# Attention and Mamba layers, each followed by a routed mixture of experts

A Trainium2 kernel in Tile, and a series of changes to it. Each change is traced through the code, then its result is given.

The kernel takes 16 sequences of 512 tokens through an attention layer, a Mamba layer and four passes of a top-2 mixture of eight experts, in groups of up to five sequences. Each mixture scatters normalized rows from the GPSIMD queue into a DRAM `slots` tile sorted by expert, and `blocks` then walks it in blocks of 256 rows: SP loads the expert's packed weights and the rows, TensorE does both products, and ScalarE applies the GELU between them. A generator-based task loop decides the order in which the code of the sequences is traced. At the end `arrange` replays the traced instructions through a timing model and adds NoSync edges that fix one order per engine. Semaphores, tile slots and waits on data are drawn by the framework from the accesses themselves.

## The inputs

The reference program's inputs, by name, type and shape:

~~~text
L0_attn_x: float32 [16, 512, 128]
L0_attn_WQ: float32 [128, 128]
L0_attn_WK: float32 [128, 128]
L0_attn_WV: float32 [128, 128]
L0_ffn_Wg: float32 [128, 8]
L0_ffn_bg: float32 [8]
L0_ffn_W1: float32 [8, 128, 512]
L0_ffn_b1: float32 [8, 512]
L0_ffn_W2: float32 [8, 512, 128]
L0_ffn_b2: float32 [8, 128]
L1_attn_W_in: float32 [512, 128]
L1_attn_conv_w1: float32 [256, 4]
L1_attn_conv_b1: float32 [256]
L1_attn_conv_w2: float32 [256, 4]
L1_attn_conv_b2: float32 [256]
L1_attn_conv_gates: float32 [2]
L1_attn_W_x: float32 [96, 256]
L1_attn_W_dt: float32 [256, 64]
L1_attn_b_dt: float32 [256]
L1_attn_A_log: float32 [256, 16]
L1_attn_D_param: float32 [256]
L1_attn_W_out: float32 [128, 256]
L1_ffn_gate_w: float32 [128, 8]
L1_ffn_w1: float32 [8, 128, 512]
L1_ffn_b1: float32 [8, 512]
L1_ffn_w2: float32 [8, 512, 128]
L1_ffn_b2: float32 [8, 128]
L1_ffn_gamma: float32 [128]
L1_ffn_beta: float32 [128]
~~~

## The kernel

This version passes the check below. Parts that the changes do not touch are left out, as marked.

~~~python
import heapq
import itertools
import math
from contextlib import ExitStack
import concourse.bass as bass
import concourse.tile as tile
from concourse import mybir
from concourse._compat import with_exitstack
from concourse.masks import make_identity
F32 = mybir.dt.float32
I32 = mybir.dt.int32
AF = mybir.ActivationFunctionType
ALU = mybir.AluOpType
AX = mybir.AxisListType
PSUM = bass.MemoryType.PSUM
P = 128
NB, SEQ, D = 16, 512, 128
NT = SEQ // P
NTT = NB * NT
T = NB * SEQ
E, TOPK = 8, 2
F = 512
NF = F // P
CAP = int(math.ceil(1.2 * T * TOPK / E))
DI, NH = 256, 2
NS = 16
RANK = 64
NCH = 2
PAD = 6
EPS = 1e-5
HIDDEN = -1e30
LEAST = -1e29
NBG = 5
NTG = NBG * NT
BS = 256
LBS = 8
NJ = BS // P
WIDE = F + NF * D + NF + D
def n_blocks(nb):
    return nb * SEQ * TOPK // BS + E - 1
NBLK = n_blocks(NBG)
GROUPS = ((4, 4, 4, 4), (2, 4, 5, 5), (2, 4, 5, 5), (5, 5, 4, 2))
NSLOTS = 4
LAG = 2
LOOK = 40
SWITCH = 300
END = object()
class Op:
    def __init__(self, i):
        self.members = [i]
        self.engine = i.engine
        self.pre, self.post = set(), []
        self.tiles = []
SET_OF = {AF.Gelu_apprx_tanh: 0, AF.Gelu: 1, AF.Exp: 2, AF.Silu: 3, AF.Ln: 4}
def arrange(tc):
    EngineType = mybir.EngineType
    PE, DVE, ACT, POOL, SP = (
        EngineType.PE, EngineType.DVE, EngineType.Activation, EngineType.Pool, EngineType.SP,
    )
    def size(ap):
        return math.prod(n for _, n in ap[1:])
    def accesses(i):
        for side, writes in ((i.ins, False), (i.outs, True)):
            for a in side:
                if hasattr(a, "bass_ap"):
                    yield a, writes
    ops, unit = [], None
    for i in tc.nc.cur_f.blocks[-1].instructions:
        if type(i).__name__ == "BassTilePoolBoundary":
            continue
        if i.engine == SP and unit is not None:
            unit.members.append(i)
            if type(i).__name__ == "InstDMACopy":
                unit = None
            continue
        op = Op(i)
        ops.append(op)
        if type(i).__name__ == "InstTensorLoad":
            unit = op
    def reach(a, dram):
        b = a.bass_ap
        if a.dynamic_ap_info is not None or not isinstance(b.offset, int):
            return 0, 1 << 40
        ap = [tuple(s) for s in b.ap]
        at = b.offset
        if not dram:
            at %= max(ap[0][0], 1)
            ap = ap[1:]
        return at, at + 1 + sum(s * (n - 1) for s, n in ap)
    past = {}
    tiles = {t.name: t for t in tc.tiles}
    for n, op in enumerate(ops):
        for i in op.members:
            for a, writes in accesses(i):
                name = a.bass_ap.tensor.name
                t = tiles.get(name)
                dram = t is None or t.space == bass.MemoryType.DRAM
                lo, hi = reach(a, dram) if dram or t.space != PSUM else (0, 1)
                mine = past.setdefault(name, [])
                for m, engine, wrote, start, end in mine:
                    free = writes and wrote and engine == op.engine == POOL and name.startswith("slots")
                    if (writes or wrote) and lo < end and start < hi and m != n and not free:
                        op.pre.add(m)
                mine.append((n, op.engine, writes, lo, hi))
                if t is not None and t not in op.tiles:
                    op.tiles.append(t)
    for n, op in enumerate(ops):
        for m in op.pre:
            ops[m].post.append(n)
    def cost(op):
        i = op.members[-1]
        kind = type(i).__name__
        if not hasattr(i.outs[0], "bass_ap"):
            return 0.05, 0.05
        out = i.outs[0].ap
        if kind == "InstDMACopy":
            return {POOL: 1.25, SP: 0.37, ACT: 0.2}[op.engine] + 0.9 * (len(op.members) > 1), None
        n = size(out)
        if op.engine == PE:
            width = max(n, P) * 0.00084
            return (width + 0.002) * (1 if i.is_transpose else 2), width + 0.17
        if kind == "InstTensorReduce":
            n = size(i.ins[0].ap)
        if op.engine == DVE:
            if getattr(i, "is_tensor_tensor_scan", False):
                n *= 2
            elif n >= 1024:
                n *= 1.15
            return 0.07 + n / 960, 0.15 + n / 960
        if op.engine == ACT:
            return 0.14 + n * 0.0009, 0.24 + n * 0.0009
        return 0.2 + n * 0.0021, 0.25 + n * 0.0021
    SIGNAL = 0.04
    queue, slot, users = {}, {}, {}
    for op in ops:
        for t in op.tiles:
            if t.name not in slot:
                q = queue.setdefault(t.tag, [])
                slot[t.name] = len(q)
                q.append(t)
            users[t.name] = users.get(t.name, 0) + 1
    free = {tag: [0.0] * q[0].tag_meta.bufs for tag, q in queue.items()}
    given = dict.fromkeys(queue, 0)
    held = set()
    gone = {}
    clock = dict.fromkeys((PE, DVE, ACT, POOL, SP), 0.0)
    coming = {e: [] for e in clock}
    ready = {e: [] for e in clock}
    count = [len(op.pre) for op in ops]
    when = [0.0] * len(ops)
    order = {e: [] for e in clock}
    for n, op in enumerate(ops):
        if not op.pre:
            heapq.heappush(coming[op.engine], (0.0, n))
    dma, table = 0.0, None
    lanes = {True: [0.0] * 8, False: [0.0] * 8}
    beat, busy, full = 0, {}, True
    BEAT = 3.4133
    def slot_time(op):
        at = 0.0
        for t in op.tiles:
            if t.name not in held:
                if slot[t.name] != given[t.tag] or not free[t.tag]:
                    return None
                at = max(at, free[t.tag][0])
        return at
    def pick(e):
        now = clock[e]
        while coming[e] and coming[e][0][0] <= now:
            heapq.heappush(ready[e], heapq.heappop(coming[e])[1])
        aside, best, other = [], None, None
        while ready[e] and len(aside) < LOOK:
            n = ready[e][0]
            if other is not None and n > other + SWITCH:
                break
            at = slot_time(ops[n])
            if at is not None and at <= now:
                s = SET_OF.get(getattr(ops[n].members[0], "func", None), table)
                if e != ACT or s == table:
                    best = now, n
                    break
                if other is None:
                    other = n
                aside.append(heapq.heappop(ready[e]))
                continue
            aside.append(heapq.heappop(ready[e]))
            if at is not None:
                best = min(best, (at, n)) if best else (at, n)
        for n in aside:
            heapq.heappush(ready[e], n)
        if other is not None and (best is None or best[0] > now):
            best = now, other
        if (best is None or best[0] > now) and coming[e]:
            at, n = coming[e][0]
            s = slot_time(ops[n])
            if best is None or at < best[0]:
                best = (at, n if s is not None and s <= at else None)
        return best
    left = len(ops)
    while left:
        found = [(p[0], e) for e in clock if (p := pick(e)) is not None]
        at, e = min(found, key=lambda f: f[0])
        n = pick(e)[1]
        if n is None:
            clock[e] = at
            continue
        op = ops[n]
        if n in ready[e]:
            ready[e].remove(n)
            heapq.heapify(ready[e])
        else:
            coming[e].remove((at, n))
            heapq.heapify(coming[e])
        for t in op.tiles:
            if t.name not in held:
                heapq.heappop(free[t.tag])
                held.add(t.name)
                given[t.tag] += 1
        i = op.members[-1]
        start = max(at, clock[e])
        took, whole = cost(op)
        if whole is None:
            start = max(start, lanes[e == POOL].pop(0))
            a = i.ins[0].ap if i.outs[0].dynamic_ap_info is not None else i.outs[0].ap
            dma = max(dma, start + took + 0.1) + math.prod(s[1] for s in a) * 4 / 300e3
            end = dma + 1.4
            lanes[e == POOL].append(end)
        else:
            if e == ACT and (s := SET_OF.get(getattr(i, "func", None), table)) != table:
                start, table = start + 1.3, s
            if e == PE:
                while beat < int(start / BEAT):
                    share = busy.pop(beat, 0.0) / BEAT
                    full = share >= 0.5 if full else share > 0.8
                    beat += 1
                extra = whole - took / (1 if i.is_transpose else 2)
                took *= 1 if full else 2
                b = int(start / BEAT)
                busy[b] = busy.get(b, 0.0) + took
                whole = took + extra
            end = start + whole
        clock[e] = start + took
        order[e].append(op)
        left -= 1
        for m in op.post:
            count[m] -= 1
            when[m] = max(when[m], end + SIGNAL if ops[m].engine != e or whole is None else clock[e])
            if not count[m]:
                heapq.heappush(coming[ops[m].engine], (when[m], m))
        for t in op.tiles:
            users[t.name] -= 1
            gone[t.name] = max(gone.get(t.name, 0.0), end + SIGNAL)
            if not users[t.name]:
                heapq.heappush(free[t.tag], gone[t.name])
    behind = mybir.DependencyInfo(mybir.DependencyClass.NoSync, mybir.DependencyReason.SCHED_ONLY)
    for line in order.values():
        line = [i for op in line for i in op.members]
        for a, b in zip(line, line[1:]):
            tc.add_manual_dep(b, a.name, behind, reason="the order of the list schedule")
@with_exitstack
def macaron_kernel(ctx: ExitStack, tc: tile.TileContext, a: dict, out: bass.AP):
    nc = tc.nc
    def pool(name, bufs, **kw):
        return ctx.enter_context(tc.tile_pool(name=name, bufs=bufs, **kw))
# ... lines 265 to 267 left out
    xn_p = pool("xn", 2)
    xT_p = pool("xT", 3)
    lg_p = pool("lg", 5)
    route_p = pool("route", 1)
# ... lines 272 to 275 left out
    s_p = pool("scan", 5)
    dram = pool("dram", 2, space=bass.MemoryType.DRAM)
    ps_h = pool("ps_h", 1, space=PSUM)
    ps_b = pool("ps_b", 1, space=PSUM)
    ps_t = pool("ps_t", 1, space=PSUM)
    ps_s = pool("ps_s", 1, space=PSUM)
    ps_a = pool("ps_a", 2, space=PSUM)
    ident = const.tile([P, P], F32, name="ident")
    make_identity(nc, ident)
    x = []
    for b in range(NB):
        xb = xpool.tile([P, NT, D], F32, name=f"x_{b}")
        nc.sync.dma_start(out=xb, in_=a["L0_attn_x"][b].rearrange("(j p) d -> p j d", p=P))
        x.append(xb)
    def load(name, src, shape):
        t = const.tile(shape, F32, name=name)
        nc.scalar.dma_start(out=t, in_=src)
        return t
# ... lines 294 to 301 left out
    wc = [const.tile([P, NH, 4, P], F32, name=f"wc{i}") for i in range(2)]
# ... lines 303 to 310 left out
    rev = const.tile([P, E], F32, name="rev")
    for e in range(E):
        nc.gpsimd.memset(rev[:, e : e + 1], float(E - e))
    ones = const.tile([P, P], F32, name="ones")
    nc.gpsimd.memset(ones, 1.0)
    tril = const.tile([P, P], F32, name="tril")
    nc.gpsimd.affine_select(
        out=tril, in_=ones, compare_op=ALU.is_ge, fill=0.0, base=0, pattern=[[-1, P]],
        channel_multiplier=1,
    )
    upper = const.tile([P, P], F32, name="upper")
    nc.gpsimd.affine_select(
        out=upper, in_=ones, compare_op=ALU.is_gt, fill=0.0, base=0, pattern=[[1, P]],
        channel_multiplier=-1,
    )
    restart = const.tile([P, E, TOPK, NTG], F32, name="restart")
    nc.gpsimd.memset(restart, 1.0)
    nc.gpsimd.memset(restart[:, :, 0, 0:1], 0.0)
    blk_i = const.tile([P, NBLK], I32, name="blk_i")
    nc.gpsimd.iota(blk_i, pattern=[[1, NBLK]], base=0, channel_multiplier=0)
    blk = const.tile([P, NBLK], F32, name="blk")
    nc.vector.tensor_copy(blk, blk_i)
    empty = const.tile([P, 1, D], F32, name="empty")
    nc.gpsimd.memset(empty, 0.0)
    slots = []
    for g in range(NSLOTS):
        t = dram.tile([NBLK * BS, D], F32, name=f"slots_{g}", bufs=1)
        nc.gpsimd.dma_start(
            out=t.rearrange("(j p) d -> p j d", p=P), in_=empty.to_broadcast([P, NBLK * NJ, D])
        )
        slots.append(t)
    packed = []
    for pre, names in (("L0_ffn_", ("W1", "W2", "b1", "b2")), ("L1_ffn_", ("w1", "w2", "b1", "b2"))):
        t = dram.tile([P, E, WIDE], F32, name=f"packed_{pre}", bufs=1)
        w1d, w2d, b1d, b2d = (a[pre + n] for n in names)
        at = 0
        for src in (w1d, w2d.rearrange("p e f d -> p e (f d)"), b1d, b2d.unsqueeze(0).to_broadcast([P, E, D])):
            n = src.shape[2]
            nc.sync.dma_start(out=t[:, :, at : at + n], in_=src)
            at += n
        packed.append(t)
    def mamba_constants():
        nc.scalar.activation(am, am, AF.Exp)
        nc.vector.tensor_scalar(am, am, -1.0, None, ALU.mult)
        for i, t in enumerate(cw):
            for h in range(NH):
                diag = m_p.tile([P, 4, P], F32, name="diag", tag="cv0")
                for k in range(4):
                    nc.vector.tensor_scalar(diag[:, k, :], ident, t[:, h, k : k + 1], None, ALU.mult)
                pt = ps_t.tile([P, 4, P], F32, name="ps_t")
                nc.tensor.matmul(
                    pt.rearrange("p k d -> p (k d)"), ones, diag.rearrange("p k d -> p (k d)"),
                    start=True, stop=True,
                )
                nc.vector.tensor_tensor(
                    wc[i][:, h], pt,
                    win[:, h * P : (h + 1) * P].unsqueeze(1).to_broadcast([P, 4, P]), ALU.mult,
                )
        gm = small.tile([P, 1], F32, name="gm")
        nc.vector.tensor_reduce(gm, gates, AX.X, ALU.max)
        nc.vector.tensor_scalar(gates, gates, gm, None, ALU.subtract)
        nc.scalar.activation(gates, gates, AF.Exp)
        nc.vector.tensor_reduce(gm, gates, AX.X, ALU.add)
        nc.vector.reciprocal(gm, gm)
        nc.vector.tensor_scalar(gates, gates, gm, None, ALU.mult)
    def moments(xb):
        stat = small.tile([P, NT, 6], F32, name="stat")
        mv = small.tile([P, NT, 2], F32, name="mv")
        for j in range(NT):
            nc.vector.bn_stats(stat[:, j, :], xb[:, j, :])
        for j in range(NT):
            nc.vector.bn_aggr(mv[:, j, :], stat[:, j, :])
        return mv[:, :, 0], mv[:, :, 1]
    def rsqrt(v, n):
        h = small.tile([P, n], I32, name="guess")
        nc.vector.tensor_scalar(h, v.bitcast(I32), 1, None, ALU.logical_shift_right)
        nc.vector.tensor_scalar(h, h, -1.0, float(0x5F3759DF), ALU.mult, ALU.add)
        y = h.bitcast(F32)
        t = small.tile([P, n], F32, name="newton")
        for i in range(3):
            nc.vector.scalar_tensor_tensor(t, v, -0.5, y, ALU.mult, ALU.mult)
            nc.vector.tensor_tensor(t, t, y, ALU.mult)
            nc.vector.scalar_tensor_tensor(y if i < 2 else v, t, 1.5, y, ALU.add, ALU.mult)
    def scaled(xb, scale, off):
        xn = xn_p.tile([P, NT, D], F32, name="xn")
        for j in range(NT):
            nc.scalar.activation(
                xn[:, j, :], xb[:, j, :], AF.Identity, bias=off[:, j : j + 1], scale=scale[:, j : j + 1]
            )
        return xn
    def normalized(xb):
        mean, var = moments(xb)
        rs = small.tile([P, NT], F32, name="rs")
        nc.vector.tensor_scalar(rs, var, EPS, None, ALU.add)
        rsqrt(rs, NT)
        off = small.tile([P, NT], F32, name="off")
        nc.vector.scalar_tensor_tensor(off, mean, -1.0, rs, ALU.mult, ALU.mult)
        return scaled(xb, rs, off)
    def transpose(src, psum):
        for j in range(NT):
            nc.tensor.transpose(psum[:, j * P : (j + 1) * P], src[:, j, :], ident)
    def bc(v, n):
        return v.unsqueeze(2).to_broadcast([P, n, E])
    def route(lg, n):
        def tile_(name, shape, pool=route_p, **kw):
            return pool.tile([P, NTG, *shape[2:]], F32, name=name, **kw)[:, :n]
# ... lines 417 to 448 left out
    def moe(layer, members, n_call):
# ... lines 450 to 453 left out
        def front(b):
            if st["lg"] is None:
                st["lg"] = lg_p.tile([P, NTG, E], F32, name="lg", bufs=3)
# ... lines 457 to 459 left out
            q = small.tile([P, 2, NT], F32, name="q", bufs=NB + 2)
            off = small.tile([P, 2, NT], F32, name="off2", bufs=NB + 2)
# ... lines 462 to 469 left out
            pt = ps_t.tile([P, SEQ], F32, name="ps_t")
            transpose(xn, pt)
            xT = xT_p.tile([D, PAD + SEQ], F32, name="xT")[:, :SEQ]
# ... lines 473 to 477 left out
            pg = ps_t.tile([P, NT, E], F32, name="ps_t")
# ... lines 479 to 490 left out
        def routes():
            weight, chosen = route(st["lg"][:, :n], n)
            whole = lg_p.tile([P, TOPK, NTG], I32, name="whole")
            expert_of = lg_p.tile([P, NBLK], I32, name="expert_of")
            tot = route_p.tile([P, E, TOPK, NTG], F32, name="tot")
            run = route_p.tile([P, E, TOPK, NTG], F32, name="run")
            if n < NTG:
                nc.vector.memset(tot[:, :, :, n:], 0.0)
            for k, c in enumerate(chosen):
                pt = ps_t.tile([P, NTG, E], F32, name="ps_t")[:, :n]
# ... lines 501 to 506 left out
            count = lg_p.tile([P, TOPK, E], F32, name="count")
            nc.vector.tensor_copy(count, run[:, :, :, NTG - 1].rearrange("p e k -> p k e"))
            nb = route_p.tile([P, E], F32, name="nb")
            nc.vector.tensor_scalar(nb, count[:, TOPK - 1, :], float(BS - 1), None, ALU.add)
            ni = route_p.tile([P, E], I32, name="ni")
# ... lines 512 to 514 left out
            upto = route_p.tile([P, E], F32, name="upto")
            nc.vector.tensor_tensor_scan(upto, ones[:, :E], nb, 0.0, ALU.mult, ALU.add)
            first = lg_p.tile([P, E], F32, name="first")
            nc.vector.tensor_tensor(first, upto, nb, ALU.subtract)
            nc.vector.tensor_scalar(first, first, float(BS), None, ALU.mult)
            past = route_p.tile([P, NBLK, E], F32, name="past")
# ... lines 521 to 524 left out
            eo = route_p.tile([P, NBLK], F32, name="eo")
# ... lines 526 to 532 left out
            slot = lg_p.tile([P, TOPK, NTG], F32, name="slot")
            for k, c in enumerate(chosen):
                pt = ps_t.tile([P, NTG, E], F32, name="ps_t")[:, :n]
                nc.tensor.matmul(pt, upper, c, start=True, stop=True)
                pos = route_p.tile([P, NTG, E], F32, name="pos")[:, :n]
# ... lines 538 to 547 left out
        def scatter(b):
            q, off = st[b]
            key = f"scatter_{n_call}"
            for j in range(NT):
                i = tile_at(b, j)
                row = bl_p.tile([P, D], F32, name="row", bufs=6)
# ... lines 554 to 557 left out
                for k in range(TOPK):
                    ins = nc.gpsimd.indirect_dma_start(
                        out=dst,
                        out_offset=bass.IndirectOffsetOnAxis(ap=st["whole"][:, k, i : i + 1], axis=0),
                        in_=row,
                        in_offset=None,
                    )
                    tc.declare_no_dep(ins.ins, group=key, reason="each choice has a slot of its own")
                    tc.add_to_no_dep_group(key, ins.ins)
                yield
        def second_product(hT, w2b, b2b, rows):
            py = ps_b.tile([P, NJ, D], F32, name="ps_b")
            for j in range(NJ):
                for f in range(NF):
                    nc.tensor.matmul(
                        py[:, j, :], hT[:, f, j * P : (j + 1) * P], w2b[:, f, :],
                        start=f == 0, stop=f == NF - 1,
                    )
            yo = bl_p.tile([P, NJ, D], F32, name="yo", bufs=4)
            nc.vector.tensor_tensor(yo, py, b2b.unsqueeze(1).to_broadcast([P, NJ, D]), ALU.add)
            return rows, yo
        def store(rows, yo):
            nc.scalar.dma_start(out=st["results"][rows, :].rearrange("(j p) d -> p j d", p=P), in_=yo)
        def blocks():
            act = AF.Gelu_apprx_tanh if layer == 0 else AF.Gelu
            st["results"] = dram.tile([NBLK * BS, D], F32, name="results", bufs=8)
            def fetch(i):
                e = nc.sync.value_load(st["expert_of"][0:1, i : i + 1], min_val=0, max_val=E - 1)
                wb = we_p.tile([P, WIDE], F32, name="wb")
                nc.sync.dma_start(
                    out=wb, in_=packed[layer][:, bass.ds(e, 1), :].rearrange("p o f -> p (o f)")
                )
                xs = bl_p.tile([P, NJ, D], F32, name="xs", bufs=3)
                nc.sync.dma_start(
                    out=xs,
                    in_=dst[i * BS : (i + 1) * BS, :].rearrange("(j p) d -> p j d", p=P),
                )
                w1b, wb = wb[:, :F], wb[:, F:]
                w2b = wb[:, : NF * D].rearrange("p (f d) -> p f d", f=NF)
                b1b, b2b = wb[:, NF * D : NF * D + NF], wb[:, NF * D + NF :]
                return w1b, w2b, b1b, b2b, xs
            def turned(xs):
                pt = ps_b.tile([P, BS], F32, name="ps_b")
                for j in range(NJ):
                    nc.tensor.transpose(pt[:, j * P : (j + 1) * P], xs[:, j, :], ident)
                xT = bl_p.tile([D, BS], F32, name="bl_xT")
                if layer == 0:
                    nc.vector.tensor_copy(xT, pt)
                else:
                    nc.scalar.activation(xT, pt, AF.Identity, bias=beta, scale=gamma)
                return xT
            held, ahead = None, fetch(0)
            unstored = None
            xT = turned(ahead[-1])
            for i in range(nblk):
                w1b, w2b, b1b, b2b, _ = ahead
                hT = bl_p.tile([P, NF, BS], F32, name="hT")
                ph = ps_h.tile([P, NF, BS], F32, name="ps_h")
                nxt = None
                for f in range(NF):
                    nc.tensor.matmul(
                        ph[:, f, :], w1b[:, f * P : (f + 1) * P], xT, start=True, stop=True
                    )
                    if f == NF // 2 - 1 and i + 1 < nblk:
                        ahead = fetch(i + 1)
                        nxt = turned(ahead[-1])
                xT = nxt
                def gelu(f):
                    return nc.scalar.activation(hT[:, f, :], ph[:, f, :], act, bias=b1b[:, f : f + 1])
                for f in range(NF):
                    gelu(f)
                if unstored is not None:
                    store(*unstored)
                    unstored = None
                if held is not None:
                    unstored = second_product(*held)
                held = hT, w2b, b2b, slice(i * BS, (i + 1) * BS)
                if i == nblk - 1:
                    store(*unstored)
                    store(*second_product(*held))
                yield
        def back(b):
# ... lines 640 to 644 left out
            def combine(j, k, gt):
                i = tile_at(b, j)
                xj = x[b][:, j, :]
                if layer == 1 and k == 0:
                    nc.vector.tensor_scalar(
                        xj, xj, q[:, 0, j : j + 1], off[:, 0, j : j + 1], ALU.mult, ALU.add
                    )
                nc.vector.scalar_tensor_tensor(
                    xj, gt, st["weight"][k][:, i : i + 1], xj, ALU.mult, ALU.add
                )
            for j in range(NT):
                i = tile_at(b, j)
                for k in range(TOPK):
                    gt = bl_p.tile([P, D], F32, name="gt", bufs=6)
# ... lines 659 to 677 left out
    def capacity(sts):
        for k in range(TOPK):
            for g, st in enumerate(sts):
                ahead = route_p.tile([P, E], F32, name="ahead")
# ... lines 682 to 689 left out
                pos = route_p.tile([P, NTG, E], F32, name="pos")[:, :n]
# ... lines 691 to 693 left out
                place = route_p.tile([P, NTG], F32, name="place")[:, :n]
# ... lines 695 to 698 left out
    def attention(b):
        scale = D ** -0.5
        xn = normalized(x[b])
        pt = ps_a.tile([P, SEQ], F32, name="ps_a")
        transpose(xn, pt)
        xT = xT_p.tile([D, PAD + SEQ], F32, name="xT")[:, :SEQ]
# ... lines 705 to 707 left out
        both = m_p.tile([P, 2, SEQ], F32, name="a_qk", tag=f"cv{b % 2}")
        for i, n in enumerate("qk"):
            pq = ps_a.tile([P, SEQ], F32, name="ps_a")
# ... lines 711 to 715 left out
        pv = ps_s.tile([P, NT, D], F32, name="ps_s1")
        for j in range(NT):
            nc.tensor.matmul(pv[:, j, :], xT[:, j * P : (j + 1) * P], wa["v"], start=True, stop=True)
        v = m_p.tile([P, NH, SEQ], F32, name="a_v", tag="dx", bufs=2)[:, 0, :].rearrange(
# ... lines 720 to 723 left out
        for i in range(NT):
            n = (i + 1) * P
            s = ps_a.tile([P, SEQ], F32, name="ps_a")
            nc.tensor.matmul(s[:, :n], q[:, i * P : n], k[:, :n], start=True, stop=True)
            nc.vector.tensor_tensor(s[:, i * P : n], s[:, i * P : n], tril, ALU.mult)
            m = m_p.tile([P, NH, SEQ], F32, name="a_m", tag="zs", bufs=3)[:, 0, :]
            nc.vector.tensor_scalar(m[:, :n], s[:, :n], 0.0, HIDDEN, ALU.is_equal, ALU.mult)
            nc.vector.tensor_tensor(m[:, :n], m[:, :n], s[:, :n], ALU.add)
            g = small.tile([P, 1], F32, name="a_g")
            nc.vector.tensor_reduce(g, m[:, :n], AX.X, ALU.max)
            nc.vector.tensor_scalar(g, g, LEAST, -scale, ALU.max, ALU.mult)
            pr = m_p.tile([P, NH, SEQ], F32, name="a_p", tag="xc", bufs=3)[:, 0, :]
            z = small.tile([P, 1], F32, name="a_z")
            nc.scalar.activation(pr[:, :n], m[:, :n], AF.Exp, bias=g, scale=scale, accum_out=z)
            nc.vector.reciprocal(z, z)
            pp = ps_s.tile([P, SEQ], F32, name="ps_s0")
            for j in range(i + 1):
                nc.tensor.transpose(pp[:, j * P : (j + 1) * P], pr[:, j * P : (j + 1) * P], ident)
            pT = m_p.tile([P, NH, SEQ], F32, name="a_pT", tag="dl", bufs=2)[:, 0, :]
            nc.scalar.copy(pT[:, :n], pp[:, :n])
            po = ps_s.tile([P, SEQ], F32, name="ps_s1")[:, :D]
# ... lines 745 to 750 left out
    def mamba(b):
        st = {}
        def before():
            xn = normalized(x[b])
            pt = ps_t.tile([P, SEQ], F32, name="ps_t")
            transpose(xn, pt)
            xT = xT_p.tile([D, PAD + SEQ], F32, name="xT")
            nc.vector.memset(xT[:, :PAD], 0.0)
            nc.scalar.copy(xT[:, PAD:], pt)
            yield
            zs = m_p.tile([P, NH, SEQ], F32, name="zs", bufs=3)
            for h in range(NH):
                ph = ps_t.tile([P, SEQ], F32, name="ps_t")
                nc.tensor.matmul(
                    ph, win[:, DI + h * P : DI + (h + 1) * P], xT[:, PAD:], start=True, stop=True
                )
                nc.scalar.copy(zs[:, h, :], ph)
                yield
            xc = m_p.tile([P, NH, SEQ], F32, name="xc", bufs=3)
            cv = [m_p.tile([P, NH, SEQ], F32, name=f"cv{i}") for i in range(2)]
            for h in range(NH):
                for i, dil in enumerate((1, 2)):
                    ph = ps_t.tile([P, SEQ], F32, name="ps_t")
                    for k in range(4):
                        at = PAD - dil * (3 - k)
                        nc.tensor.matmul(
                            ph, wc[i][:, h, k, :], xT[:, at : at + SEQ], start=k == 0, stop=k == 3
                        )
                    nc.scalar.activation(
                        cv[i][:, h, :], ph, AF.Identity, bias=cb[i][:, h : h + 1]
                    )
                    yield
            nc.scalar.activation(cv[1], cv[1], AF.Silu)
            nc.scalar.activation(cv[0], cv[0], AF.Silu)
            nc.scalar.activation(zs, zs, AF.Silu)
            nc.vector.tensor_scalar(xc, cv[0], gates[:, 0:1], None, ALU.mult)
            nc.vector.scalar_tensor_tensor(xc, cv[1], gates[:, 1:2], xc, ALU.mult, ALU.add)
            st.update(zs=zs, xc=xc)
            yield
        def delta():
            xc = st["xc"]
            both = m_p.tile([RANK + 2 * NS, SEQ], F32, name="both")
            ph = ps_t.tile([P, SEQ], F32, name="ps_t")
            for h in range(NH):
                nc.tensor.matmul(
                    ph[: RANK + 2 * NS, :], wx[:, h, :], xc[:, h, :], start=h == 0, stop=h == NH - 1
                )
            nc.scalar.copy(both, ph[: RANK + 2 * NS, :])
            rows = dram.tile([2, NS, SEQ], F32, name="rows", bufs=3)
            nc.sync.dma_start(out=rows.rearrange("c n s -> (c n) s"), in_=both[RANK:, :])
            dl = m_p.tile([P, NH, SEQ], F32, name="dl", bufs=2)
            ex = m_p.tile([P, NH, SEQ], F32, name="ex", tag="cv0")
            tmp = m_p.tile([P, NH, SEQ], F32, name="tmp", tag="cv1")
            for h in range(NH):
                ph = ps_t.tile([P, SEQ], F32, name="ps_t")
                nc.tensor.matmul(
                    ph, wdt[:, h * P : (h + 1) * P], both[:RANK, :], start=True, stop=True
                )
                nc.scalar.activation(dl[:, h, :], ph, AF.Relu, bias=bdt[:, h : h + 1])
                nc.scalar.activation(ex[:, h, :], ph, AF.Abs, bias=bdt[:, h : h + 1])
            yield
            nc.scalar.activation(ex, ex, AF.Exp, scale=-1.0)
# ... lines 813 to 819 left out
            dx = m_p.tile([P, NH, SEQ], F32, name="dx", bufs=2)
# ... lines 821 to 823 left out
        def states():
            zs, xc, dl, dx, rows = (st[n] for n in ("zs", "xc", "dl", "dx", "rows"))
            py = []
            for g in range(NS // NCH):
                bc = []
                for n, name in enumerate(("B", "C")):
                    t = bc_p.tile([P, NCH, SEQ], F32, name=name, bufs=2 + n)
# ... lines 831 to 837 left out
                for h in range(NH):
                    u = s_p.tile([P, NCH, SEQ], F32, name="u")
# ... lines 840 to 842 left out
                    for i in range(NCH):
                        n = g * NCH + i
                        da = ps_a.tile([P, SEQ], F32, name="ps_a")
# ... lines 846 to 852 left out
                    def later(g=g, h=h, u=u):
                        if not py:
                            for n in range(NH):
                                py.append(ps_s.tile([P, SEQ], F32, name=f"ps_s{n}"))
                        for i in range(NCH):
                            nc.tensor.matmul(
                                py[h],
                                ident,
                                u[:, i, :],
                                start=g == 0 and i == 0,
                                stop=g == NS // NCH - 1 and i == NCH - 1,
                            )
                    yield later
            def end():
# ... lines 867 to 872 left out
                po = ps_t.tile([P, NT, D], F32, name="ps_t")
# ... lines 874 to 885 left out
    PE, DVE, ACT, POOL = range(4)
    PACE = 100
    WINDOW = 1.0
    def split(sizes):
        ends = list(itertools.accumulate(sizes))
        return [range(end - size, end) for size, end in zip(sizes, ends)]
# ... lines 892 to 895 left out
    def of(n, b):
        return next(g for g, m in enumerate(moes[n]) if b in m["members"])
    def steps(gen, *costs):
        costs = iter(costs)
        cost = None
        for _ in gen:
            cost = next(costs, cost)
            yield cost
    def call(fn, *cost):
        fn()
        yield cost
    def scatters(m):
        for b in m["members"]:
            for _ in m["scatter"](b):
                yield 0, 0, 0, 3.2, 3.2
    FRONT = ((1, 3.5, 3, 0, 9), (1, 0.3, 0, 0, 3))
    ATTENTION = ((1, 3.2, 3, 0, 9), (3, 0, 2.5, 0, 5), (2, 2.5, 2.2, 0, 3.5))
    START = ((1, 3.2, 3, 0, 9), (1, 0, 0.6, 0, 1), (1, 0, 0.6, 0, 1), *[(4, 0, 0.7, 0, 4)] * 4, (0, 3.2, 4.6, 0, 8))
    DELTA = ((4, 0, 3.6, 0, 10), (0, 2, 2.4, 0, 5), (0, 2.4, 2.4, 0, 5), (0, 1.3, 0, 0, 2))
    def back(n, b):
        yield from steps(moes[n][of(n, b)]["back"](b), *[(0, 1.2, 0, 2.6, 2.6)] * NT, (0, 0, 0, 0, 3), (0, 1, 0, 0, 2))
        if n == 3:
            nc.sync.dma_start(out=out[b].rearrange("(j p) d -> p j d", p=P), in_=x[b])
            yield 0, 0, 0, 0, 0
    parts = [mamba(b) for b in range(NB)]
    pending = []
    def states(b):
# ... lines 923 to 928 left out
        last = pending.pop()
        def end():
            last()
            st["end"]()
            tasks["end", b]["done"] = max(clock) + 8
        pending.append(end)
    def flush():
        while pending:
            pending.pop(0)()
        yield 2, 6, 0, 0, 10
    tasks = {}
    def task(name, gen, engine, rank, after=(), lock=None):
        tasks[name] = {
            "gen": gen, "engine": engine, "rank": rank, "after": list(after), "lock": lock,
            "ready": 0.0, "done": None,
        }
    EARLY = -1e4
# ... lines 946 to 993 left out
    task(("flush",), flush(), DVE, NB * PACE, [("states", NB - 1)])
    clock = [0.0] * 4
    left = [name for name in tasks if name[0] != "end"]
    owner = {}
    while left:
        ready = []
        for name in left:
            t = tasks[name]
            ends = [tasks[o]["done"] for o in t["after"]]
            if None not in ends and owner.get(t["lock"], name) == name:
                ready.append((max([clock[t["engine"]], t["ready"], *ends]), t["rank"], name))
        first = min(ready)[0]
        at, _, name = min((r for r in ready if r[0] <= first + WINDOW), key=lambda r: (r[1], r[0]))
        t = tasks[name]
        cost = next(t["gen"], None)
        if cost is None:
            t["done"] = max(at, t["ready"])
            left.remove(name)
            owner.pop(t["lock"], None)
            continue
        if t["lock"]:
            owner[t["lock"]] = name
        for e, c in enumerate(cost[:4]):
            if c:
                clock[e] = max(clock[e], at) + c
        t["ready"] = max([at + cost[4]] + [clock[e] for e in range(4) if cost[e]])
    arrange(tc)
def kernel(**inputs):
    import concourse.bacc as bacc
    import numpy as np
    from concourse.bass_utils import run_bass_kernel_spmd
    def turned(w):
        return w.T
    def halves(w):
        return np.moveaxis(w.reshape(NH, P, *w.shape[1:]), 0, 1)
    layout = {
        "L0_attn_WQ": turned,
        "L0_attn_WK": turned,
        "L0_attn_WV": turned,
        "L0_ffn_bg": lambda w: w.reshape(1, E),
        "L1_attn_W_in": turned,
        "L1_attn_conv_gates": lambda w: w.reshape(1, 2),
        "L1_attn_W_x": lambda w: halves(w.T),
        "L1_attn_W_dt": turned,
        "L1_attn_W_out": lambda w: halves(w.T),
        "L1_ffn_gamma": lambda w: w.reshape(D, 1),
        "L1_ffn_beta": lambda w: w.reshape(D, 1),
    }
    for n in ("conv_w1", "conv_w2", "conv_b1", "conv_b2", "b_dt", "A_log", "D_param"):
        layout[f"L1_attn_{n}"] = halves
    for w1, b1, w2 in (("L0_ffn_W1", "L0_ffn_b1", "L0_ffn_W2"), ("L1_ffn_w1", "L1_ffn_b1", "L1_ffn_w2")):
        layout[w1] = lambda w: w.transpose(1, 0, 2)
        layout[b1] = lambda w: w.reshape(E, NF, P).transpose(2, 0, 1)
        layout[w2] = lambda w: w.reshape(E, NF, P, D).transpose(2, 0, 1, 3)
    nc = bacc.Bacc("TRN2", target_bir_lowering=False, num_devices=1)
    arrays, aps = {}, {}
    for name, v in inputs.items():
        v = np.ascontiguousarray(layout.get(name, lambda w: w)(np.asarray(v)))
        arrays[f"in_{name}"] = v
        aps[name] = nc.dram_tensor(f"in_{name}", v.shape, mybir.dt.from_np(v.dtype), kind="ExternalInput").ap()
    out = nc.dram_tensor("out_0", (NB, SEQ, D), F32, kind="ExternalOutput").ap()
    with tile.TileContext(nc) as tc:
        macaron_kernel(tc, aps, out)
    r = run_bass_kernel_spmd(nc, [arrays], core_ids=[0])
    return r.results[0]["out_0"]
~~~

## The check

Each version is built for the chip and then run in the instruction-level simulator with its race detector on. The run must end, and the outputs must be finite and agree with the reference within bounds. A version can fail by a data race (a PSUM bank conflict among them), a semaphore race, a deadlock, NaN or inf, wrong values, a read of memory that it has not written, or a refusal by the build. The simulator fills memory that was never written with NaN and refuses most reads of bytes that still belong to an earlier tile. Tile gives a tile its slot at its first write; tiles of one tag take their slots in the order in which the code first writes them, while other ready work may be reordered; a deadlock over slots is found when the kernel is built.

## Change 1, to the kernel above

~~~diff
--- before.py
+++ after.py
@@ -114,7 +114,7 @@
             return 0.05, 0.05
         out = i.outs[0].ap
         if kind == "InstDMACopy":
-            return {POOL: 1.25, SP: 0.37, ACT: 0.2}[op.engine] + 0.9 * (len(op.members) > 1), None
+            return {POOL: 1.25, SP: 0.4, ACT: 0.4}[op.engine] + 0.9 * (len(op.members) > 1), None
         n = size(out)
         if op.engine == PE:
             width = max(n, P) * 0.00084
~~~

In `arrange`, the modelled issue cost of a DMA becomes 0.4 on both SP and ACT, in place of 0.37 and 0.2. Two things are to be checked: whether the per-engine order that `arrange` now emits agrees with the slot order of every tag and closes no cycle, and whether the two constants reach only the modelled clocks and leave `op.pre` as it was.

The figure that `cost` returns for a DMA becomes `took`. An operation enters `coming` only when `count[m]` is 0, so every member of its `op.pre` has been emitted. For a tile not yet in `held`, `slot_time` returns None unless `slot[t.name]` equals `given[t.tag]` and `free[t.tag]` has an entry, and a slot goes back to `free` only once `users[t.name]` is 0. Whatever the times are, the tiles of a tag take their slots in code order, each after the last user of the tile whose slot it takes. Every `add_manual_dep` edge joins neighbours of one engine's emitted line. A fill of `slots` is a POOL write too and so not in the `op.pre` of the scatters, but it needs only `empty` and stands far earlier in code order, so POOL emits it before any scatter has its index. Data, slot and manual edges all run forward in one sequence of emissions, so no cycle closes.

From `took` the constants go into `clock[e]`, `dma` and `end`, and from there into `when`, `gone` and `free`, which hold times. `op.pre` and `op.post` are filled from `accesses` and `reach`, in loops that stand above `def cost`. They look at names, engines, offsets and ranges, so `op.pre` is the same set with 0.4 as with 0.37 and 0.2.

Verdict: it passes the check.

Result: the version passed the check.

## Change 2, to the kernel above

~~~diff
--- before.py
+++ after.py
@@ -220,7 +220,6 @@
         start = max(at, clock[e])
         took, whole = cost(op)
         if whole is None:
-            start = max(start, lanes[e == POOL].pop(0))
             a = i.ins[0].ap if i.outs[0].dynamic_ap_info is not None else i.outs[0].ap
             dma = max(dma, start + took + 0.1) + math.prod(s[1] for s in a) * 4 / 300e3
             end = dma + 1.4
~~~

In `arrange`, a DMA's modelled start no longer waits for an entry popped from `lanes`, while `lanes[e == POOL].append(end)` stays. Two things are to be checked: whether the order emitted without that wait still respects every edge in `op.pre` and the slot order of each tag, and whether no remaining code depends on the length or contents of `lanes`.

A DMA's `start` is now the `max(at, clock[e])` of the line above, and `end` follows from it through `dma`. By then the operation has already been chosen. `pick` draws only from `coming` and `ready`, which an operation enters when `count[m]` reaches 0, that is, after all of its `op.pre`. `slot_time` refuses a tile not yet in `held` whose `slot[t.name]` differs from `given[t.tag]`, or whose tag has nothing in `free`. The popped value only pushed `start` back and took part in neither test. The emitted sequence therefore still respects every edge of `op.pre` and the slot order of each tag, and the manual edges, drawn between neighbours in `order`, run along it.

`lanes` is built once as two lists of eight zeros. The one remaining use, `lanes[e == POOL].append(end)`, adds an entry per DMA to a list that nothing reads. `slot_time`, `pick` and `cost` do not name it, and the closing loop walks `order.values()`. With no `pop(0)` left, neither the length nor the contents of the lists decide anything.

Verdict: it passes the check.

Result: the version passed the check.

## Change 3, to the kernel above

~~~diff
--- before.py
+++ after.py
@@ -335,10 +335,11 @@
     slots = []
     for g in range(NSLOTS):
         t = dram.tile([NBLK * BS, D], F32, name=f"slots_{g}", bufs=1)
-        nc.gpsimd.dma_start(
+        slots.append(t)
+    def clear(t):
+        nc.sync.dma_start(
             out=t.rearrange("(j p) d -> p j d", p=P), in_=empty.to_broadcast([P, NBLK * NJ, D])
         )
-        slots.append(t)
     packed = []
     for pre, names in (("L0_ffn_", ("W1", "W2", "b1", "b2")), ("L1_ffn_", ("w1", "w2", "b1", "b2"))):
         t = dram.tile([P, E, WIDE], F32, name=f"packed_{pre}", bufs=1)
~~~

The `nc.gpsimd.dma_start` that filled each `slots` tile from `empty` is replaced by a function `clear`, which issues that fill on `nc.sync`. Two things are to be checked: whether every row of `dst` that `fetch` loads into `xs` has been written by then, and whether the fill of each `slots` tile is ordered before the scatters of `row` into it.

The fill is now the body of `clear(t)`, and the loop over `range(NSLOTS)` ends with `slots.append(t)`. The changed lines contain no call of `clear`, and the lines left out belong to a kernel that had no such name. No fill is traced for any of the four tiles, which leaves the scatters with `in_=row` as the writers. A group of four sequences scatters 4 × 512 × 2 = 4096 rows. `first` is multiplied by `float(BS)`, so each expert's rows begin at a multiple of 256, and an expert whose count is not such a multiple leaves the tail of its last block unwritten. `n_blocks(4)` is 16 + 7 = 23 blocks, 5888 rows, which is 1792 more than are scattered. `fetch` loads all 256 rows of `dst[i * BS : (i + 1) * BS, :]` into `xs`.

With no fill there is nothing to order before the scatters. The load does follow the scatters it reads from, yet the padding rows in its block have had no writer. The simulator holds NaN in them, and the load of the first partly filled block of a `slots` tile reads it.

Verdict: it produces NaN or inf.

Result: the version produced NaN or inf.

~~~text
NonfiniteError: slots_0_211 has 27136 nan elements, 82.8125%
~~~

## Change 4, to the kernel above

~~~diff
--- before.py
+++ after.py
@@ -335,10 +335,11 @@
     slots = []
     for g in range(NSLOTS):
         t = dram.tile([NBLK * BS, D], F32, name=f"slots_{g}", bufs=1)
-        nc.gpsimd.dma_start(
+        slots.append(t)
+    def clear(t):
+        nc.sync.dma_start(
             out=t.rearrange("(j p) d -> p j d", p=P), in_=empty.to_broadcast([P, NBLK * NJ, D])
         )
-        slots.append(t)
     packed = []
     for pre, names in (("L0_ffn_", ("W1", "W2", "b1", "b2")), ("L1_ffn_", ("w1", "w2", "b1", "b2"))):
         t = dram.tile([P, E, WIDE], F32, name=f"packed_{pre}", bufs=1)
@@ -349,6 +350,8 @@
             nc.sync.dma_start(out=t[:, :, at : at + n], in_=src)
             at += n
         packed.append(t)
+        for s in slots[len(packed) * 2 - 2 : len(packed) * 2]:
+            clear(s)
     def mamba_constants():
         nc.scalar.activation(am, am, AF.Exp)
         nc.vector.tensor_scalar(am, am, -1.0, None, ALU.mult)
@@ -612,18 +615,18 @@
             for i in range(nblk):
                 w1b, w2b, b1b, b2b, _ = ahead
                 hT = bl_p.tile([P, NF, BS], F32, name="hT")
-                ph = ps_h.tile([P, NF, BS], F32, name="ps_h")
+                ph = [ps_h.tile([P, NF // 2, BS], F32, name=f"ps_h{f}") for f in range(2)]
                 nxt = None
                 for f in range(NF):
                     nc.tensor.matmul(
-                        ph[:, f, :], w1b[:, f * P : (f + 1) * P], xT, start=True, stop=True
+                        ph[f // 2][:, f % 2, :], w1b[:, f * P : (f + 1) * P], xT, start=True, stop=True
                     )
                     if f == NF // 2 - 1 and i + 1 < nblk:
                         ahead = fetch(i + 1)
                         nxt = turned(ahead[-1])
                 xT = nxt
                 def gelu(f):
-                    return nc.scalar.activation(hT[:, f, :], ph[:, f, :], act, bias=b1b[:, f : f + 1])
+                    return nc.scalar.activation(hT[:, f, :], ph[f // 2][:, f % 2, :], act, bias=b1b[:, f : f + 1])
                 for f in range(NF):
                     gelu(f)
                 if unstored is not None:
~~~

The fills of `slots` move to `nc.sync` through `clear`, called inside the `packed` loop, and `ph` becomes two half-size PSUM tiles, `ps_h0` and `ps_h1`. Two things are to be checked: whether all four `slots` tiles are filled before any scatter or `fetch` touches them, and whether `ps_h0` and `ps_h1` fit the PSUM banks and get their slots without a cycle.

After `packed.append(t)` the length of `packed` is 1, then 2, so the slices are `slots[0:2]` and `slots[2:4]`: `clear` runs once for each of the four tiles. This is setup code, traced ahead of every scatter and `fetch`. The fill is a write on SP, and `free` in `arrange` exempts only pairs with both engines POOL, so each scatter has the fill in its `op.pre`. The framework sees the same overlap and makes the later DMA wait for the fill's semaphore, the order that the Trainium skill's page "DMA: Bandwidth & Descriptors" requires between queues.

`ph` was 4 × 256 × 4 bytes = 4 KiB, two banks. `ps_h0` and `ps_h1` are 2 × 256 × 4 = 2 KiB, one bank each with `bufs` 1, so the bank count is unchanged. For f = 0 to 3, `f // 2` and `f % 2` give (0,0), (0,1), (1,0), (1,1), in the matmuls and in `gelu` alike. Each half waits for two `gelu` reads of the block before, which need that block's matmuls, its `wb` and an `hT` slot. The waits descend in block number and close no cycle.

Verdict: it passes the check.

Result: the version passed the check.

## Change 5, on top of change 1

~~~diff
--- before.py
+++ after.py
@@ -1,3 +1,4 @@
+import contextlib
 import heapq
 import itertools
 import math
@@ -43,7 +44,7 @@
 NSLOTS = 4
 LAG = 2
 LOOK = 40
-SWITCH = 300
+AHEAD = 300
 END = object()
 class Op:
     def __init__(self, i):
@@ -130,7 +131,7 @@
         if op.engine == ACT:
             return 0.14 + n * 0.0009, 0.24 + n * 0.0009
         return 0.2 + n * 0.0021, 0.25 + n * 0.0021
-    SIGNAL = 0.04
+    SIGNAL = 0.06
     queue, slot, users = {}, {}, {}
     for op in ops:
         for t in op.tiles:
@@ -153,7 +154,6 @@
         if not op.pre:
             heapq.heappush(coming[op.engine], (0.0, n))
     dma, table = 0.0, None
-    lanes = {True: [0.0] * 8, False: [0.0] * 8}
     beat, busy, full = 0, {}, True
     BEAT = 3.4133
     def slot_time(op):
@@ -168,28 +168,18 @@
         now = clock[e]
         while coming[e] and coming[e][0][0] <= now:
             heapq.heappush(ready[e], heapq.heappop(coming[e])[1])
-        aside, best, other = [], None, None
+        aside, best = [], None
         while ready[e] and len(aside) < LOOK:
             n = ready[e][0]
-            if other is not None and n > other + SWITCH:
-                break
             at = slot_time(ops[n])
             if at is not None and at <= now:
-                s = SET_OF.get(getattr(ops[n].members[0], "func", None), table)
-                if e != ACT or s == table:
-                    best = now, n
-                    break
-                if other is None:
-                    other = n
-                aside.append(heapq.heappop(ready[e]))
-                continue
+                best = now, n
+                break
             aside.append(heapq.heappop(ready[e]))
             if at is not None:
                 best = min(best, (at, n)) if best else (at, n)
         for n in aside:
             heapq.heappush(ready[e], n)
-        if other is not None and (best is None or best[0] > now):
-            best = now, other
         if (best is None or best[0] > now) and coming[e]:
             at, n = coming[e][0]
             s = slot_time(ops[n])
@@ -220,11 +210,9 @@
         start = max(at, clock[e])
         took, whole = cost(op)
         if whole is None:
-            start = max(start, lanes[e == POOL].pop(0))
             a = i.ins[0].ap if i.outs[0].dynamic_ap_info is not None else i.outs[0].ap
             dma = max(dma, start + took + 0.1) + math.prod(s[1] for s in a) * 4 / 300e3
             end = dma + 1.4
-            lanes[e == POOL].append(end)
         else:
             if e == ACT and (s := SET_OF.get(getattr(i, "func", None), table)) != table:
                 start, table = start + 1.3, s
@@ -257,6 +245,7 @@
         line = [i for op in line for i in op.members]
         for a, b in zip(line, line[1:]):
             tc.add_manual_dep(b, a.name, behind, reason="the order of the list schedule")
+    return max(clock.values())
 @with_exitstack
 def macaron_kernel(ctx: ExitStack, tc: tile.TileContext, a: dict, out: bass.AP):
     nc = tc.nc
@@ -581,12 +570,18 @@
         def blocks():
             act = AF.Gelu_apprx_tanh if layer == 0 else AF.Gelu
             st["results"] = dram.tile([NBLK * BS, D], F32, name="results", bufs=8)
+            behind = contextlib.nullcontext()
             def fetch(i):
-                e = nc.sync.value_load(st["expert_of"][0:1, i : i + 1], min_val=0, max_val=E - 1)
+                nonlocal behind
+                with behind:
+                    e = nc.sync.value_load(
+                        st["expert_of"][0:1, i : i + 1], min_val=0, max_val=E - 1
+                    )
                 wb = we_p.tile([P, WIDE], F32, name="wb")
-                nc.sync.dma_start(
+                done = nc.sync.dma_start(
                     out=wb, in_=packed[layer][:, bass.ds(e, 1), :].rearrange("p o f -> p (o f)")
                 )
+                behind = tc.issue_after(done.ins)
                 xs = bl_p.tile([P, NJ, D], F32, name="xs", bufs=3)
                 nc.sync.dma_start(
                     out=xs,
@@ -1017,7 +1012,8 @@
             if c:
                 clock[e] = max(clock[e], at) + c
         t["ready"] = max([at + cost[4]] + [clock[e] for e in range(4) if cost[e]])
-    arrange(tc)
+    span = arrange(tc)
+    print("SPAN",span)
 def kernel(**inputs):
     import concourse.bacc as bacc
     import numpy as np
~~~

`arrange` loses its table-switch preference and `lanes`, raises `SIGNAL` and returns a span that is printed; `fetch` traces each `value_load` under `issue_after` of the previous `wb` DMA. Two things are to be checked: whether the SP order from `arrange` agrees with the `issue_after` edges, and whether the order picked without table preference and `lanes` still follows each tag's slot order.

When `arrange` meets an `InstTensorLoad` it opens a `unit`, and the SP instructions up to the next `InstDMACopy` join it. A `value_load` and its `wb` DMA are thus one `Op`, expanded contiguously in the SP line. `behind` starts as `contextlib.nullcontext()`; later it puts the `value_load` of one fetch behind the `wb` DMA of the fetch before. Both units first write a tile of tag `wb`, and `slot_time` returns None while `slot[t.name] != given[t.tag]`, so the earlier unit is always emitted first. The `issue_after` edges point the same way as the SP chain.

`pick` now takes the lowest ready index whose `slot_time` is not after `now`, and `slot_time` itself is untouched: next in its tag, with an entry in `free`. `table` only adds 1.3 to `start`, and `SIGNAL` only moves `when` and `gone`. The creation, `pop` and `append` of `lanes` go together, as do `SWITCH` and its one test. Slots are still taken in code order, and returning `max(clock.values())` comes after every edge has been added.

Verdict: it passes the check.

Result: the version passed the check.
